# First version of a fused two-relation graph layer with residual and layer norm, written with explicit semaphores and two-slot rolled loops on five engines

A Trainium2 kernel in raw Bass, reviewed for correctness before it was run.

## The reference

~~~python
import numpy as np
import jax
import jax.numpy as jnp
def _softmax(x, axis=-1):
    return jax.nn.softmax(x, axis=axis)
def _gelu(x):
    return jax.nn.gelu(x, approximate=True)
def _silu(x):
    return jax.nn.silu(x)
def _sigmoid(x):
    return jax.nn.sigmoid(x)
def _layernorm(x, axis=-1, eps=1e-05):
    m = jnp.mean(x, axis=axis, keepdims=True)
    v = jnp.var(x, axis=axis, keepdims=True)
    return (x - m) / jnp.sqrt(v + eps)
def _scatter_add(tgt, idx, src, axis=0):
    return tgt.at[idx].add(src)
def _segment_sum(src, seg, n):
    return jax.ops.segment_sum(src, seg, n)
kernel_name = 'mk_adj_resnorm_d1_adj_r2_a66e38'
def setup_inputs(seed: int=0):
    np.random.seed(seed)
    _w = jnp.asarray
    def _rec_inputs():
        import jax
        import jax.numpy as jnp
        _gk = jax.random.key(seed)
        x = -0.0005963 + 1.001 * jax.random.normal(jax.random.fold_in(_gk, 1), (2048, 256), jnp.float32)
        _w = (1.0 + jnp.arange(2048, dtype=jnp.float32)) ** (-0.5)
        _w = _w / _w.mean()
        _pij = jnp.clip(0.0078125 * _w[:, None] * _w[None, :], 0.0, 1.0)
        _a = jax.random.uniform(jax.random.fold_in(_gk, 2), (2048, 2048)) < _pij
        _af = _a.astype(jnp.float32)
        adj = _af
        return (x, adj)
    x, adj = _rec_inputs()
    def _L0_gnn_setup():
        import jax, jax.numpy as jnp
        import numpy as np
        N = 3072
        D_IN = 256
        D_OUT = 256
        DENSITY = 0.005
        key = jax.random.key(seed)
        ks = jax.random.split(key, 12)
        x = jax.random.normal(ks[0], (N, D_IN), dtype=jnp.float32)
        adj_a = (jax.random.uniform(ks[1], (N, N)) < DENSITY).astype(jnp.float32)
        adj_b = (jax.random.uniform(ks[2], (N, N)) < DENSITY).astype(jnp.float32)
        W_sa = jax.random.normal(ks[3], (D_IN, D_OUT), dtype=jnp.float32) * (1.414 / np.sqrt(D_IN + D_OUT))
        a_sa = jax.random.normal(ks[4], (1, 2 * D_OUT), dtype=jnp.float32) * (1.414 / np.sqrt(1 + 2 * D_OUT))
        stdv = 1.0 / np.sqrt(D_OUT)
        W_gcnb = jax.random.uniform(ks[5], (D_IN, D_OUT), minval=-stdv, maxval=stdv, dtype=jnp.float32)
        b_gcnb = jax.random.uniform(ks[6], (D_OUT,), minval=-stdv, maxval=stdv, dtype=jnp.float32)
        s = 1.0 / np.sqrt(2 * D_IN)
        Wa = jax.random.uniform(ks[7], (1, 2 * D_IN), minval=-s, maxval=s, dtype=jnp.float32)
        ba = jax.random.uniform(ks[8], (1,), minval=-s, maxval=s, dtype=jnp.float32)
        Wb = jax.random.uniform(ks[9], (1, 2 * D_IN), minval=-s, maxval=s, dtype=jnp.float32)
        bb = jax.random.uniform(ks[10], (1,), minval=-s, maxval=s, dtype=jnp.float32)
        return {'x': x, 'adj_a': adj_a, 'adj_b': adj_b, 'W_sa': W_sa, 'a_sa': a_sa, 'W_gcnb': W_gcnb, 'b_gcnb': b_gcnb, 'Wa': Wa, 'ba': ba, 'Wb': Wb, 'bb': bb}
    _L0_gnn_all = _L0_gnn_setup()
    _L0_gnn_in = {k: v for k, v in _L0_gnn_all.items() if k in ('W_sa', 'a_sa', 'W_gcnb', 'b_gcnb', 'Wa', 'ba', 'Wb', 'bb')}
    del _L0_gnn_all
    return {'x': x, 'adj': adj, 'L0_gnn_W_sa': _L0_gnn_in['W_sa'], 'L0_gnn_a_sa': _L0_gnn_in['a_sa'], 'L0_gnn_W_gcnb': _L0_gnn_in['W_gcnb'], 'L0_gnn_b_gcnb': _L0_gnn_in['b_gcnb'], 'L0_gnn_Wa': _L0_gnn_in['Wa'], 'L0_gnn_ba': _L0_gnn_in['ba'], 'L0_gnn_Wb': _L0_gnn_in['Wb'], 'L0_gnn_bb': _L0_gnn_in['bb']}
def reference(x, adj, L0_gnn_W_sa, L0_gnn_a_sa, L0_gnn_W_gcnb, L0_gnn_b_gcnb, L0_gnn_Wa, L0_gnn_ba, L0_gnn_Wb, L0_gnn_bb):
    import jax
    import jax.numpy as jnp
    def _L0_gnn_ref(x, adj_a, adj_b, W_sa, a_sa, W_gcnb, b_gcnb, Wa, ba, Wb, bb):
        import jax, jax.numpy as jnp
        import numpy as np
        N = 3072
        D_IN = 256
        D_OUT = 256
        DENSITY = 0.005
        type_sum_a = adj_a @ x
        type_sum_b = adj_b @ x
        attn_a = jax.nn.sigmoid(jnp.concatenate([type_sum_a, x], axis=1) @ Wa.T + ba)
        attn_b = jax.nn.sigmoid(jnp.concatenate([type_sum_b, x], axis=1) @ Wb.T + bb)
        h = x @ W_sa
        Hd = h.shape[1]
        s_left = h @ a_sa[0, :Hd]
        s_right = h @ a_sa[0, Hd:]
        scores = s_left[:, None] + s_right[None, :]
        e = jnp.where(adj_a != 0, jnp.exp(-jax.nn.leaky_relu(scores, 0.01)), 0.0)
        attn = e / (jnp.sum(e, axis=1, keepdims=True) + 1e-05)
        x_a = attn @ h
        x_b = adj_b @ (x @ W_gcnb) + b_gcnb
        return jax.nn.sigmoid(attn_a * x_a + attn_b * x_b)
    x = _layernorm(x + _L0_gnn_ref(x, adj, adj, L0_gnn_W_sa, L0_gnn_a_sa, L0_gnn_W_gcnb, L0_gnn_b_gcnb, L0_gnn_Wa, L0_gnn_ba, L0_gnn_Wb, L0_gnn_bb), axis=-1)
    return x
_drawn_inputs = setup_inputs
def setup_inputs(seed=0):
    import zlib
    import numpy as np
    out = dict(_drawn_inputs(seed))
    spreads = {}
    factors = {'L0_gnn_a_sa': 3.375, 'L0_gnn_b_gcnb': 8.0, 'L0_gnn_Wa': 3.152}
    for name, (base, spread) in spreads.items():
        noise = np.random.default_rng([zlib.crc32(name.encode()), seed]).standard_normal(out[name].shape)
        drawn = base * np.exp(spread * noise) if base else spread * noise
        out[name] = jnp.asarray(drawn.astype(out[name].dtype))
    for name, factor in factors.items():
        out[name] = (out[name] * factor).astype(out[name].dtype)
    return out
~~~

## The kernel

A first version; none has passed the check yet.

The kernel computes the attention relation, the plain relation, both sigmoid gates, the residual and the layer norm in one pass, with projections resident in SBUF. The adjacency is encoded as fp8 1.0/2.0, transposed four columns to an fp32 word on TensorE, and decoded to a 0/1 mask. The score exponential is factored as `exp(-0.01 s) * min(1, exp(-0.99 s))`, so row and column factors move into `hD` and `coef`. Rolled loops with two slots in some buffers keep all engines busy, and every handoff is a monotone semaphore.

~~~python
import concourse.bass as bass
from concourse import mybir
from contextlib import ExitStack
def gated_two_relation_gnn_kernel(
    nc: bass.Bass,
    x: bass.AP,
    adj: bass.AP,
    W_sa: bass.AP,
    a_sa: bass.AP,
    W_g: bass.AP,
    b_g: bass.AP,
    Wa: bass.AP,
    ba: bass.AP,
    Wb: bass.AP,
    bb: bass.AP,
    out: bass.AP,
):
    fp32 = mybir.dt.float32
    f32r = mybir.dt.float32r
    fp8 = mybir.dt.float8e4
    ALU = mybir.AluOpType
    ACT = mybir.ActivationFunctionType
    AX = mybir.AxisListType
    P = 128
    N, D = x.shape
    NT = N // P
    NC = D // P
    PACK = 4
    NB = NT // PACK
    EW = D + 2
    MW = D + 2
    GW = D + 4
    SLOPE = 0.01
    EPS_DEN, EPS_LN = 1e-05, 1e-05
    x_v = x.rearrange("(b p q) d -> p b (q d)", b=NB, q=PACK)
    adj_v = adj.rearrange("(b p q) j -> b q p j", b=NB, q=PACK)
    out_v = out.rearrange("(b p q) d -> b q p d", b=NB, q=PACK)
    ctx = ExitStack()
    with ctx:
        def sb(name, shape, dt=fp32):
            return ctx.enter_context(nc.sbuf_tensor(name, shape, dt))
        def pb(name):
            return ctx.enter_context(nc.psum_tensor(name, [P, 512], fp32))
        def sem(name):
            return ctx.enter_context(nc.semaphore(name))
        xs = sb("xs", [P, NT, D])
        wsa = sb("wsa", [P, NC, EW])
        wg = sb("wg", [P, NC, GW])
        a_bc = sb("a_bc", [P, 2, D])
        bg_bc = sb("bg_bc", [P, D])
        gate_bias = sb("gate_bias", [P, 2])
        adj_in = sb("adj_in", [P, 2, N])
        ident = sb("ident", [P, P])
        ones = sb("ones", [P, P])
        eps = sb("eps", [P, 1])
        minus_half = sb("minus_half", [P, 1])
        x_slot = sb("x_slot", [P, 2, D])
        xT = sb("xT", [P, 2, NC, P])
        hD = sb("hD", [P, NT, EW])
        xw_hi = sb("xw_hi", [P, NT, MW], f32r)
        xw_lo = sb("xw_lo", [P, NT, MW], f32r)
        s_rl = sb("s_rl", [P, NT, 2])
        dc = sb("dc", [P, NT, 2])
        gate_own = sb("gate_own", [P, NT, 2])
        wprod = sb("wprod", [P, D])
        sl_sq = sb("sl_sq", [P, 2, P])
        sl_bc = sb("sl_bc", [P, NT, P])
        mask8 = sb("mask8", [P, 2, N], fp8)
        maskT = sb("maskT", [P, 2, NT, P], f32r)
        su = sb("su", [P, NT, P])
        sg = sb("sg", [P, NT, P])
        eT = sb("eT", [P, 2, NT, P])
        gz = sb("gz", [P, 2])
        gt = sb("gt", [P, 2])
        gate = sb("gate", [P, 2])
        den = sb("den", [P, 1])
        rden = sb("rden", [P, 1])
        coef = sb("coef", [P, 1])
        xb_bias = sb("xb_bias", [P, D])
        xb_gated = sb("xb_gated", [P, D])
        mix = sb("mix", [P, D])
        tmix = sb("tmix", [P, D])
        res = sb("res", [P, D])
        stats = sb("stats", [P, 6])
        mean_var = sb("mean_var", [P, 2])
        var_eps = sb("var_eps", [P, 1])
        rstd = sb("rstd", [P, 1])
        y = sb("y", [P, 2, D])
        pT = [pb("pT0"), pb("pT1")]
        pE = [pb("pE0"), pb("pE1")]
        pM = [pb("pM0"), pb("pM1")]
        pS = [pb("pS0"), pb("pS1")]
        x_in = [sem(f"x_in{b}") for b in range(NB)]
        w_in = sem("w_in")
        small_in = sem("small_in")
        adj_arrived = [sem("adj_arrived0"), sem("adj_arrived1")]
        zeros_set = sem("zeros_set")
        const = sem("const")
        wprod_done = sem("wprod_done")
        wcol_done = sem("wcol_done")
        x_slot_full = sem("x_slot_full")
        xT_made = sem("xT_made")
        xT_copied = sem("xT_copied")
        proj_done = sem("proj_done")
        dc_done = sem("dc_done")
        hi_done = sem("hi_done")
        sq_done = sem("sq_done")
        pE_read = sem("pE_read")
        pM_read = sem("pM_read")
        hD_col_done = sem("hD_col_done")
        slT_made = sem("slT_made")
        sl_bc_done = sem("sl_bc_done")
        encoded = sem("encoded")
        maskT_made = sem("maskT_made")
        decoded = sem("decoded")
        su_done = sem("su_done")
        sg_done = sem("sg_done")
        eT_done = sem("eT_done")
        sums_done = sem("sums_done")
        gz_done = sem("gz_done")
        gt_done = sem("gt_done")
        gate_done = sem("gate_done")
        den_done = sem("den_done")
        rden_done = sem("rden_done")
        coef_done = sem("coef_done")
        xb_bias_done = sem("xb_bias_done")
        xb_gated_done = sem("xb_gated_done")
        mix_done = sem("mix_done")
        tmix_done = sem("tmix_done")
        res_done = sem("res_done")
        stats_done = sem("stats_done")
        var_done = sem("var_done")
        var_eps_done = sem("var_eps_done")
        rstd_done = sem("rstd_done")
        y_done = sem("y_done")
        y_out = [sem("y_out0"), sem("y_out1")]
        block = ctx.enter_context(nc.Block())
        def steps(eng, first, last, body):
            pairs = (last - first) // 2
            if pairs > 1:
                with eng.Fori(0, pairs) as r:
                    for t in (first, first + 1):
                        body(r * 2 + t, t % 2, r + t // 2)
            else:
                for t in range(first, first + 2 * pairs):
                    body(t, t % 2, t // 2)
            if (last - first) % 2:
                body(last - 1, (last - 1) % 2, (last - 1) // 2)
        def from_tile(t, n):
            return not isinstance(t, int) or t >= n
        @block.sync
        def _(sp):
            for b in range(NB):
                sp.dma_start(xs[:, PACK * b:PACK * (b + 1), :].rearrange("p q d -> p (q d)"),
                             x_v[:, b, :]).then_inc(x_in[b], 16)
            def load(b, q):
                sp.dma_start(adj_in[:, q % 2, :], adj_v[b, q]).then_inc(adj_arrived[q % 2], 16)
            def store(b, q):
                sp.wait_ge(y_done, b * PACK + (q + 1))
                sp.dma_start(out_v[b, q], y[:, q % 2, :]).then_inc(y_out[q % 2], 16)
            load(0, 0)
            load(0, 1)
            for q in range(2, PACK):
                sp.wait_ge(encoded, q - 1)
                load(0, q)
            with sp.Fori(0, NB - 1) as b:
                for q in range(PACK):
                    sp.wait_ge(encoded, b * PACK + (q + PACK - 1))
                    load(b + 1, q)
                    store(b, q)
            for q in range(PACK):
                store(NB - 1, q)
            for slot in range(2):
                sp.wait_ge(y_out[slot], 16 * (NT // 2))
        @block.gpsimd
        def _(pool):
            nc.gpsimd.memset(ident[:], 0.0).then_inc(zeros_set, 1)
            pool.wait_ge(zeros_set, 1)
            nc.gpsimd.affine_select(out=ident[:], in_=ident[:], compare_op=ALU.not_equal, fill=1.0,
                                    base=0, pattern=[[-1, P]], channel_multiplier=1).then_inc(const, 1)
            nc.gpsimd.memset(ones[:], 1.0).then_inc(const, 1)
            nc.gpsimd.memset(eps[:], EPS_LN).then_inc(const, 1)
            nc.gpsimd.memset(minus_half[:], -0.5).then_inc(const, 1)
            nc.gpsimd.memset(hD[:, :, D + 1], 0.0).then_inc(const, 1)
            def fill_slot(k, slot, _):
                if from_tile(k, 2):
                    pool.wait_ge(xT_made, k - 1)
                nc.gpsimd.tensor_copy(x_slot[:, slot, :], xs[:, k, :]).then_inc(x_slot_full, 1)
            for b in range(NB):
                pool.wait_ge(x_in[b], 16)
                if b == 0:
                    fill_slot(0, 0, 0)
                    fill_slot(1, 1, 0)
                    steps(pool, 2, PACK, fill_slot)
                else:
                    steps(pool, PACK * b, PACK * (b + 1), fill_slot)
            def inverse_deviation(t, *_):
                pool.wait_ge(var_done, t + 1)
                nc.gpsimd.tensor_tensor(var_eps[:], mean_var[:, 1:2], eps[:], ALU.add).then_inc(var_eps_done, 1)
                pool.wait_ge(var_eps_done, t + 1)
                nc.gpsimd.tensor_tensor(rstd[:], var_eps[:], minus_half[:], ALU.pow).then_inc(rstd_done, 1)
            pool.wait_ge(const, 5)
            steps(pool, 0, NT, inverse_deviation)
        @block.scalar
        def _(act):
            act.dma_start(wsa[:, :, 0:D], W_sa.rearrange("(c p) n -> p c n", p=P)).then_inc(w_in, 16)
            act.dma_start(a_bc[:].rearrange("p s n -> p (s n)"), a_sa.to_broadcast([P, 2 * D])).then_inc(w_in, 16)
            act.dma_start(wg[:, :, 0:D], W_g.rearrange("(c p) n -> p c n", p=P)).then_inc(w_in, 16)
            with nc.allow_non_contiguous_dma(reason="columns of 128 weights"):
                for n, w in enumerate((Wa, Wb)):
                    for half in range(2):
                        col = D + 2 * half + n
                        act.dma_start(wg[:, :, col], w[0, half * D:(half + 1) * D].rearrange("(c p) -> p c", p=P)
                                      ).then_inc(w_in, 16)
            act.dma_start(bg_bc[:], b_g.rearrange("(o n) -> o n", o=1).to_broadcast([P, D])).then_inc(small_in, 16)
            act.dma_start(gate_bias[:, 0:1], ba.rearrange("(o n) -> o n", o=1).to_broadcast([P, 1])).then_inc(small_in, 16)
            act.dma_start(gate_bias[:, 1:2], bb.rearrange("(o n) -> o n", o=1).to_broadcast([P, 1])).then_inc(small_in, 16)
            def projected(k, slot, _):
                act.wait_ge(proj_done, k + 1)
                nc.scalar.activation(dc[:, k, :], pE[slot][:, D:D + 2], ACT.Exp, scale=-SLOPE).then_inc(dc_done, 1)
                nc.scalar.activation(xw_hi[:, k, :], pM[slot][:, 0:MW], ACT.Copy).then_inc(hi_done, 1)
            def keep_sl(k, slot, _):
                act.wait_ge(slT_made, k + 1)
                nc.scalar.activation(sl_bc[:, k, :], pS[slot][:, 0:P], ACT.Copy).then_inc(sl_bc_done, 1)
            def projected_and_keep(k, slot, half):
                projected(k, slot, half)
                keep_sl(k - 1, 1 - slot, half)
            projected(0, 0, 0)
            steps(act, 1, NT, projected_and_keep)
            keep_sl(NT - 1, 1, 0)
            def decode(t, slot):
                act.wait_ge(maskT_made, t + 1)
                if from_tile(t, 2):
                    act.wait_ge(sums_done, t - 1)
                nc.scalar.activation(
                    maskT[:, slot].rearrange("p (b q) i -> p b q i", q=PACK),
                    pT[slot][:, :].bitcast(fp8).rearrange("p (b i q) -> p b q i", b=NB, q=PACK),
                    ACT.Copy, bias=-1.0).then_inc(decoded, 1)
            def exponentials(t):
                act.wait_ge(su_done, t + 1)
                if from_tile(t, 1):
                    act.wait_ge(eT_done, t)
                nc.scalar.activation(sg[:].rearrange("p k i -> p (k i)"), su[:].rearrange("p k i -> p (k i)"),
                                     ACT.Exp, scale=SLOPE - 1.0).then_inc(sg_done, 1)
            def gates(t):
                act.wait_ge(gz_done, t + 1)
                nc.scalar.activation(gt[:], gz[:], ACT.Tanh, scale=0.5).then_inc(gt_done, 1)
            def squash(t):
                act.wait_ge(mix_done, t + 1)
                nc.scalar.activation(tmix[:], mix[:], ACT.Tanh, scale=0.5).then_inc(tmix_done, 1)
            decode(0, 0)
            exponentials(0)
            decode(1, 1)
            exponentials(1)
            def beside_sums(t, slot, _):
                decode(t + 1, 1 - slot)
                gates(t - 1)
                exponentials(t + 1)
                squash(t - 1)
            steps(act, 1, NT - 1, beside_sums)
            for t in (NT - 2, NT - 1):
                gates(t)
                squash(t)
        @block.vector
        def _(dve):
            dve.wait_ge(w_in, 16 * 7)
            n = 0
            for c in range(NC):
                for side, col in ((1, D), (0, D + 1)):
                    nc.vector.tensor_tensor(wprod[:], wsa[:, c, 0:D], a_bc[:, side, :], ALU.mult).then_inc(wprod_done, 1)
                    n += 1
                    dve.wait_ge(wprod_done, n)
                    nc.vector.reduce_sum(wsa[:, c, col:col + 1], wprod[:], axis=AX.X).then_inc(wcol_done, 1)
            def copy_xT(k, slot):
                dve.wait_ge(xT_made, k + 1)
                if from_tile(k, 2):
                    dve.wait_ge(proj_done, k - 1)
                nc.vector.tensor_copy(xT[:, slot].rearrange("p c i -> p (c i)"), pT[slot][:, 0:D]).then_inc(xT_copied, 1)
            def projected(k, slot):
                dve.wait_ge(dc_done, k + 1)
                if from_tile(k, 2):
                    dve.wait_ge(slT_made, k - 1)
                nc.vector.tensor_scalar(sl_sq[:, slot, :], ones[:], pE[slot][:, D + 1:D + 2], None,
                                        ALU.mult).then_inc(sq_done, 1)
                nc.vector.tensor_scalar(hD[:, k, 0:D], pE[slot][:, 0:D], dc[:, k, 0:1], None, ALU.mult)
                nc.vector.tensor_copy(s_rl[:, k, :], pE[slot][:, D:D + 2]).then_inc(pE_read, 1)
                dve.wait_ge(hi_done, k + 1)
                nc.vector.tensor_tensor(xw_lo[:, k, :], pM[slot][:, 0:MW], xw_hi[:, k, :].bitcast(fp32), ALU.subtract)
                nc.vector.tensor_tensor(gate_own[:, k, :], pM[slot][:, MW:GW], gate_bias[:], ALU.add).then_inc(pM_read, 1)
            def copy_and_projected(k, slot, _):
                copy_xT(k + 1, 1 - slot)
                projected(k, slot)
            def encode(t, slot, half):
                dve.wait_ge(adj_arrived[slot], half * 16 + 16)
                if from_tile(t, 2):
                    dve.wait_ge(maskT_made, t - 1)
                nc.vector.tensor_scalar(mask8[:, slot, :], adj_in[:, slot, :], 0.0, 1.0,
                                        ALU.not_equal, ALU.add, saturate=False).then_inc(encoded, 1)
            dve.wait_ge(const, 5)
            dve.wait_ge(small_in, 48)
            copy_xT(0, 0)
            steps(dve, 0, NT // 2, copy_and_projected)
            encode(0, 0, 0)
            steps(dve, NT // 2, NT - 1, copy_and_projected)
            encode(1, 1, 0)
            projected(NT - 1, 1)
            nc.vector.tensor_copy(hD[:, :, D], dc[:, :, 0]).then_inc(hD_col_done, 1)
            dve.wait_ge(pE_read, NT)
            dve.wait_ge(pM_read, NT)
            dve.wait_ge(sl_bc_done, NT)
            def add_s(t):
                if from_tile(t, 1):
                    dve.wait_ge(sg_done, t)
                nc.vector.tensor_tensor(su[:], sl_bc[:, t, :].unsqueeze(1).to_broadcast([P, NT, P]),
                                        s_rl[:, :, 0].unsqueeze(2).to_broadcast([P, NT, P]), ALU.add).then_inc(su_done, 1)
            def weigh(t, slot):
                dve.wait_ge(sg_done, t + 1)
                dve.wait_ge(decoded, t + 1)
                if from_tile(t, 2):
                    dve.wait_ge(sums_done, t - 1)
                flat = "p k i -> p (k i)"
                nc.vector.scalar_tensor_tensor(eT[:, slot].rearrange(flat), sg[:].rearrange(flat), 1.0,
                                               maskT[:, slot].bitcast(fp32).rearrange(flat),
                                               ALU.min, ALU.mult).then_inc(eT_done, 1)
            def gate_logits(t, slot):
                dve.wait_ge(sums_done, t + 1)
                nc.vector.tensor_tensor(gz[:], pM[slot][:, D:D + 2], gate_own[:, t, :], ALU.add).then_inc(gz_done, 1)
                nc.vector.tensor_scalar(den[:], pE[slot][:, D:D + 1], dc[:, t, 1:2], EPS_DEN,
                                        ALU.mult, ALU.add).then_inc(den_done, 1)
                dve.wait_ge(den_done, t + 1)
                nc.vector.reciprocal(rden[:], den[:]).then_inc(rden_done, 1)
            def mix_sums(t, slot):
                dve.wait_ge(gt_done, t + 1)
                nc.vector.tensor_scalar(gate[:], gt[:], 0.5, 0.5, ALU.mult, ALU.add).then_inc(gate_done, 1)
                dve.wait_ge(gate_done, t + 1)
                dve.wait_ge(rden_done, t + 1)
                nc.vector.tensor_scalar(coef[:], gate[:, 0:1], dc[:, t, 1:2], rden[:, 0:1],
                                        ALU.mult, ALU.mult).then_inc(coef_done, 1)
                nc.vector.tensor_scalar(xb_bias[:], bg_bc[:], gate[:, 1:2], None, ALU.mult).then_inc(xb_bias_done, 1)
                dve.wait_ge(xb_bias_done, t + 1)
                nc.vector.scalar_tensor_tensor(xb_gated[:], pM[slot][:, 0:D], gate[:, 1:2], xb_bias[:],
                                               ALU.mult, ALU.add).then_inc(xb_gated_done, 1)
                dve.wait_ge(coef_done, t + 1)
                dve.wait_ge(xb_gated_done, t + 1)
                nc.vector.scalar_tensor_tensor(mix[:], pE[slot][:, 0:D], coef[:, 0:1], xb_gated[:],
                                               ALU.mult, ALU.add).then_inc(mix_done, 1)
            def residual(t):
                dve.wait_ge(tmix_done, t + 1)
                nc.vector.scalar_tensor_tensor(res[:], tmix[:], 0.5, xs[:, t, :], ALU.mult, ALU.add).then_inc(res_done, 1)
                dve.wait_ge(res_done, t + 1)
                nc.vector.bn_stats(stats[:], res[:]).then_inc(stats_done, 1)
                dve.wait_ge(stats_done, t + 1)
                nc.vector.bn_aggr(mean_var[:], stats[:]).then_inc(var_done, 1)
            def normalise(t, slot, half):
                dve.wait_ge(rstd_done, t + 1)
                if from_tile(t, 2):
                    dve.wait_ge(y_out[slot], half * 16)
                nc.vector.tensor_scalar(y[:, slot, :], res[:], mean_var[:, 0:1], rstd[:, 0:1],
                                        ALU.subtract, ALU.mult).then_inc(y_done, 1)
            add_s(0)
            weigh(0, 0)
            add_s(1)
            encode(2, 0, 1)
            weigh(1, 1)
            def beside_sums(t, slot, half, last_y=True):
                add_s(t + 1)
                gate_logits(t - 1, 1 - slot)
                if not isinstance(t, int) or t + 2 < NT:
                    encode(t + 2, slot, half + 1)
                mix_sums(t - 1, 1 - slot)
                weigh(t + 1, 1 - slot)
                residual(t - 1)
                normalise(t - 1, 1 - slot, half if slot else half - 1)
            beside_sums(1, 1, 0)
            steps(dve, 2, NT - 2, beside_sums)
            beside_sums(NT - 2, 0, NT // 2 - 1)
            for t in (NT - 2, NT - 1):
                gate_logits(t, t % 2)
                mix_sums(t, t % 2)
                residual(t)
                normalise(t, t % 2, t // 2)
        @block.tensor
        def _(pe):
            def transpose_x(k, slot):
                pe.wait_ge(x_slot_full, k + 1)
                if from_tile(k, 2):
                    pe.wait_ge(xT_copied, k - 1)
                for c in range(NC):
                    last = nc.tensor.transpose(pT[slot][:, c * P:(c + 1) * P], x_slot[:, slot, c * P:(c + 1) * P], ident[:])
                last.then_inc(xT_made, 1)
            def project(k, slot):
                pe.wait_ge(xT_copied, k + 1)
                if from_tile(k, 2):
                    pe.wait_ge(pE_read, k - 1)
                    pe.wait_ge(pM_read, k - 1)
                for c in range(NC):
                    nc.tensor.matmul(pE[slot][:, 0:EW], xT[:, slot, c, :], wsa[:, c, :], start=c == 0, stop=c == NC - 1)
                for c in range(NC):
                    last = nc.tensor.matmul(pM[slot][:, 0:GW], xT[:, slot, c, :], wg[:, c, :],
                                            start=c == 0, stop=c == NC - 1)
                last.then_inc(proj_done, 1)
            def transpose_sl(k, slot):
                pe.wait_ge(sq_done, k + 1)
                if from_tile(k, 2):
                    pe.wait_ge(sl_bc_done, k - 1)
                nc.tensor.transpose(pS[slot][:, 0:P], sl_sq[:, slot, :], ident[:]).then_inc(slT_made, 1)
            def all_three(k, slot, _):
                transpose_x(k + 1, 1 - slot)
                project(k, slot)
                transpose_sl(k - 1, 1 - slot)
            pe.wait_ge(const, 5)
            transpose_x(0, 0)
            transpose_x(1, 1)
            pe.wait_ge(w_in, 16 * 7)
            pe.wait_ge(wcol_done, 2 * NC)
            project(0, 0)
            steps(pe, 1, NT - 1, all_three)
            project(NT - 1, 1)
            transpose_sl(NT - 2, 0)
            transpose_sl(NT - 1, 1)
            def transpose_mask(t, slot):
                pe.wait_ge(encoded, t + 1)
                if from_tile(t, 2):
                    pe.wait_ge(decoded, t - 1)
                words = mask8[:, slot, :].bitcast(fp32)
                for b in range(NB):
                    last = nc.tensor.transpose(pT[slot][:, b * P:(b + 1) * P], words[:, b * P:(b + 1) * P], ident[:])
                last.then_inc(maskT_made, 1)
            def sums(t, slot):
                pe.wait_ge(decoded, t + 1)
                pe.wait_ge(eT_done, t + 1)
                if from_tile(t, 2):
                    pe.wait_ge(mix_done, t - 1)
                for k in range(NT):
                    ends = dict(start=k == 0, stop=k == NT - 1)
                    nc.tensor.matmul(pE[slot][:, 0:EW], eT[:, slot, k, :], hD[:, k, :], **ends)
                    nc.tensor.matmul(pM[slot][:, 0:MW], maskT[:, slot, k, :], xw_hi[:, k, :], start=k == 0, stop=False)
                    last = nc.tensor.matmul(pM[slot][:, 0:MW], maskT[:, slot, k, :], xw_lo[:, k, :],
                                            start=False, stop=k == NT - 1)
                last.then_inc(sums_done, 1)
            pe.wait_ge(xT_copied, NT)
            transpose_mask(0, 0)
            transpose_mask(1, 1)
            pe.wait_ge(hD_col_done, 1)
            pe.wait_ge(hi_done, NT)
            pe.wait_ge(pM_read, NT)
            sums(0, 0)
            def transposes_and_sums(t, slot, _):
                transpose_mask(t + 1, 1 - slot)
                sums(t, slot)
            steps(pe, 1, NT - 1, transposes_and_sums)
            sums(NT - 1, 1)
_INS = ['x', 'adj', 'L0_gnn_W_sa', 'L0_gnn_a_sa', 'L0_gnn_W_gcnb', 'L0_gnn_b_gcnb', 'L0_gnn_Wa', 'L0_gnn_ba',
        'L0_gnn_Wb', 'L0_gnn_bb']
_OUT_SHAPE, _OUT_DTYPE = (2048, 256), 'float32'
def kernel(**inputs):
    import numpy as _np
    import concourse.bacc as _bacc
    from concourse import mybir as _mybir
    from concourse.bass_utils import run_bass_kernel_spmd as _run
    nc = _bacc.Bacc("TRN2", target_bir_lowering=False, num_devices=1)
    arrays, args = {}, []
    for name in _INS:
        a = _np.ascontiguousarray(inputs[name])
        arrays[f"in_{name}_dram"] = a
        args.append(nc.dram_tensor(f"in_{name}_dram", a.shape, _mybir.dt.from_np(a.dtype), kind="ExternalInput").ap())
    args.append(nc.dram_tensor("out_dram", _OUT_SHAPE, _mybir.dt.from_np(_np.dtype(_OUT_DTYPE)),
                               kind="ExternalOutput").ap())
    gated_two_relation_gnn_kernel(nc, *args)
    r = _run(nc, [arrays], core_ids=[0])
    return r.results[0]["out_dram"]
~~~

## The check

The check is the build for the chip, then a run in the instruction-level simulator with its race detector on. The run must end, and the outputs must be finite and agree with the reference within bounds. The ways it can end:

A. it passes
B. a data race: two accesses to the same memory (SBUF, PSUM or DRAM) that nothing orders, a PSUM bank conflict among them
C. a semaphore race: a wait that different increments can meet, or an increment or clear that is not ordered with a wait and can change what the wait sees
D. deadlock or hang: instructions wait on each other for ever, whether the build finds the cycle, the simulator stops, or the run times out
E. NaN or inf turns up in an output or on the way
F. wrong values: finite, but they differ from the reference by more than the check allows
G. a read of memory that was never written or still holds another tile's data, or an access out of bounds
H. the build refuses the kernel: no space, an operand or instruction that the hardware rules do not allow, or a check of the builder such as low-precision accumulation
I. the chip stops the program with an error

## The review, before the run

**Layout and algebra (safe).** Tile k=4b+q holds rows 512b+4p+q. Word 128b+i of the encoded mask packs columns 512b+4i+0..3, so the decode's `"p (b i q) -> p b q i"` gives the same column order as `xs` and `hD`. Bytes are 0x38 or 0x40, so every transposed word is a finite normal fp32.
- `pE` column D is s_right and column D+1 is s_left, matching `((1, D), (0, D + 1))`.
- Gate columns D and D+1 multiply the neighbour sum; D+2 and D+3 multiply x.
- The +0.5 dropped from the outer sigmoid cancels in the layer norm.
- Scores have a standard deviation near 5, so the Exp cannot overflow.

**Space (safe).** SBUF use is about 162 KiB per partition. The eight PSUM tensors take one bank each, and the widest matmul output is 260 fp32.

**Initialisation (safe).** `hD` column D+1 is memset, column D is copied after `dc_done` reaches 16, and the two extra `wsa` columns are guarded by `wcol_done` 4. `w_in` counts 7×16, `small_in` 48, `const` 5.

**PSUM (safe).**
- DVE reads `pE` only after `dc_done`, and `pM` only after `hi_done`. `pE_read` and `pM_read` therefore cover ScalarE's reads too, and `project` waits for both.
- In the second phase `sums` waits for `mix_done >= t-1`.
- `pT` passes between phases on `pe.wait_ge(xT_copied, NT)`.
- The `pE` and `pM` accumulation groups lie in different banks.

**DMA reuse (safe).** Loading tile 4(b+1)+q waits for `encoded >= 4b+q+3`, which is tile t-2 encoded. `normalise` waits for 16·(t//2) on its `y_out` slot. At most one transfer per slot semaphore is in flight.

**Same-engine order.** Read-after-write pairs on DVE and GpSimd have waits (`den_done`, `gate_done`, `res_done`, `var_eps_done`). `wprod` is rewritten directly after `reduce_sum` reads it, a write-after-read that in-order execution covers. The `hD` and `xw_lo` writes carry no increment and rely on the later instruction that posts `pE_read` or `pM_read`.

**Second-phase progress (safe).** At step t, DVE needs `sums_done >= t`, `gt_done >= t` and `decoded >= t+2`. ScalarE and TensorE can supply each from work already issued. `encode(15)` falls at t=13, and the tail handles tiles 14 and 15.

**First trips of the rolled loops (least trusted).** `from_tile` returns True for any non-integer t, so a guarded wait inside `Fori` also runs on the first trip.
- Most thresholds are then 0 or more: `project` gets k-1=0, `copy_xT(k+1)` gets 0, `normalise` gets 0.
- In `steps(dve, 0, NT // 2, copy_and_projected)`, k=2r. `dve.wait_ge(slT_made, k - 1)` asks for -1 at r=0.
- In `steps(pe, 1, NT - 1, all_three)`, `transpose_sl(k - 1, ...)` reaches `pe.wait_ge(sl_bc_done, k - 1)` with its own k=0. That is -1 again.

GpSimd's `fill_slot` would have had the same -1, but there tiles 0 and 1 are peeled under `if b == 0`. The s_left path has no such peel.

If the wait compares the register as unsigned, the threshold is 2^32-1. DVE would then stop before its first `sq_done`, `pE_read` and `pM_read`. TensorE would stop in `transpose_sl(0)` on its own -1 wait or for lack of `sq_done`, and ScalarE would stop waiting for `slT_made`. If the comparison is signed, both waits pass at once and nothing else found here breaks. No line of the kernel settles which holds.

**Builder risks.** These are `ALU.pow` as a GpSimd `tensor_tensor`, `saturate=False`, and pointer scalars at loop-dependent offsets (`dc[:, k, 0:1]`). Float32r operands are produced as float32r and have even widths.

Chances: A 36, B 6, C 1, D 41, E 1, F 4, G 1, H 9, I 1.

Forecast: D

## The result

The version failed with a data race.

~~~text
RaceCondition: Single-core race (core 0)
WRITE(wprod) without proper synchronization with prior op READ(wprod) which is DVE instruction #2, but this WRITE is only synchronized with DVE instructions through #1.
Prior Instruction I-421 : DVE TensorReduce wait:S[wprod_done]>=1 out=[dt.float32@wsa_set+256:[[516, 128], [1, 1]]] in=[dt.float32@wprod_set:[[256, 128], [1, 256]]] op=AluOpType.add axis=AxisListType.X  update:S[wcol_done]++1
Current Instruction I-422 : DVE TensorTensor out=[dt.float32@wprod_set:[[256, 128], [1, 256]]] in=[dt.float32@wsa_set:[[516, 128], [1, 256]], dt.float32@a_bc_set:[[512, 128], [1, 256]]] op=AluOpType.mult  update:S[wprod_done]++1
~~~

## The repair

A later version passed the same check. Against the failing version:

~~~diff
--- before.py
+++ after.py
@@ -17,7 +17,7 @@
 ):
     fp32 = mybir.dt.float32
     f32r = mybir.dt.float32r
-    fp8 = mybir.dt.float8e4
+    u8 = mybir.dt.uint8
     ALU = mybir.AluOpType
     ACT = mybir.ActivationFunctionType
     AX = mybir.AxisListType
@@ -62,10 +62,10 @@
         s_rl = sb("s_rl", [P, NT, 2])
         dc = sb("dc", [P, NT, 2])
         gate_own = sb("gate_own", [P, NT, 2])
-        wprod = sb("wprod", [P, D])
+        wprod = sb("wprod", [P, 2 * NC, D])
         sl_sq = sb("sl_sq", [P, 2, P])
         sl_bc = sb("sl_bc", [P, NT, P])
-        mask8 = sb("mask8", [P, 2, N], fp8)
+        mask8 = sb("mask8", [P, 2, N], u8)
         maskT = sb("maskT", [P, 2, NT, P], f32r)
         su = sb("su", [P, NT, P])
         sg = sb("sg", [P, NT, P])
@@ -234,7 +234,7 @@
                     act.wait_ge(sums_done, t - 1)
                 nc.scalar.activation(
                     maskT[:, slot].rearrange("p (b q) i -> p b q i", q=PACK),
-                    pT[slot][:, :].bitcast(fp8).rearrange("p (b i q) -> p b q i", b=NB, q=PACK),
+                    pT[slot][:, :].bitcast(u8).rearrange("p (b i q) -> p b q i", b=NB, q=PACK),
                     ACT.Copy, bias=-1.0).then_inc(decoded, 1)
             def exponentials(t):
                 act.wait_ge(su_done, t + 1)
@@ -267,10 +267,10 @@
             n = 0
             for c in range(NC):
                 for side, col in ((1, D), (0, D + 1)):
-                    nc.vector.tensor_tensor(wprod[:], wsa[:, c, 0:D], a_bc[:, side, :], ALU.mult).then_inc(wprod_done, 1)
+                    nc.vector.tensor_tensor(wprod[:, n, :], wsa[:, c, 0:D], a_bc[:, side, :], ALU.mult).then_inc(wprod_done, 1)
                     n += 1
                     dve.wait_ge(wprod_done, n)
-                    nc.vector.reduce_sum(wsa[:, c, col:col + 1], wprod[:], axis=AX.X).then_inc(wcol_done, 1)
+                    nc.vector.reduce_sum(wsa[:, c, col:col + 1], wprod[:, n - 1, :], axis=AX.X).then_inc(wcol_done, 1)
             def copy_xT(k, slot):
                 dve.wait_ge(xT_made, k + 1)
                 if from_tile(k, 2):
@@ -295,11 +295,13 @@
                 if from_tile(t, 2):
                     dve.wait_ge(maskT_made, t - 1)
                 nc.vector.tensor_scalar(mask8[:, slot, :], adj_in[:, slot, :], 0.0, 1.0,
-                                        ALU.not_equal, ALU.add, saturate=False).then_inc(encoded, 1)
+                                        ALU.not_equal, ALU.add).then_inc(encoded, 1)
             dve.wait_ge(const, 5)
             dve.wait_ge(small_in, 48)
             copy_xT(0, 0)
-            steps(dve, 0, NT // 2, copy_and_projected)
+            copy_and_projected(0, 0, 0)
+            copy_and_projected(1, 1, 0)
+            steps(dve, 2, NT // 2, copy_and_projected)
             encode(0, 0, 0)
             steps(dve, NT // 2, NT - 1, copy_and_projected)
             encode(1, 1, 0)
@@ -349,7 +351,7 @@
                 nc.vector.scalar_tensor_tensor(res[:], tmix[:], 0.5, xs[:, t, :], ALU.mult, ALU.add).then_inc(res_done, 1)
                 dve.wait_ge(res_done, t + 1)
                 nc.vector.bn_stats(stats[:], res[:]).then_inc(stats_done, 1)
-                dve.wait_ge(stats_done, t + 1)
+            def variance(t):
                 nc.vector.bn_aggr(mean_var[:], stats[:]).then_inc(var_done, 1)
             def normalise(t, slot, half):
                 dve.wait_ge(rstd_done, t + 1)
@@ -362,22 +364,29 @@
             add_s(1)
             encode(2, 0, 1)
             weigh(1, 1)
-            def beside_sums(t, slot, half, last_y=True):
+            def beside_sums(t, slot, half):
                 add_s(t + 1)
+                if from_tile(t, 2):
+                    normalise(t - 2, slot, half - 1)
                 gate_logits(t - 1, 1 - slot)
+                mix_sums(t - 1, 1 - slot)
                 if not isinstance(t, int) or t + 2 < NT:
                     encode(t + 2, slot, half + 1)
-                mix_sums(t - 1, 1 - slot)
+                residual(t - 1)
+                dve.wait_ge(stats_done, t)
                 weigh(t + 1, 1 - slot)
-                residual(t - 1)
-                normalise(t - 1, 1 - slot, half if slot else half - 1)
-            beside_sums(1, 1, 0)
-            steps(dve, 2, NT - 2, beside_sums)
+                variance(t - 1)
+            for t in (1, 2, 3):
+                beside_sums(t, t % 2, t // 2)
+            steps(dve, 4, NT - 2, beside_sums)
             beside_sums(NT - 2, 0, NT // 2 - 1)
+            normalise(NT - 3, 1, NT // 2 - 2)
             for t in (NT - 2, NT - 1):
                 gate_logits(t, t % 2)
                 mix_sums(t, t % 2)
                 residual(t)
+                dve.wait_ge(stats_done, t + 1)
+                variance(t)
                 normalise(t, t % 2, t // 2)
         @block.tensor
         def _(pe):
@@ -414,7 +423,9 @@
             pe.wait_ge(w_in, 16 * 7)
             pe.wait_ge(wcol_done, 2 * NC)
             project(0, 0)
-            steps(pe, 1, NT - 1, all_three)
+            all_three(1, 1, 0)
+            all_three(2, 0, 1)
+            steps(pe, 3, NT - 1, all_three)
             project(NT - 1, 1)
             transpose_sl(NT - 2, 0)
             transpose_sl(NT - 1, 1)
~~~

## Which parts matter

Each of these was run through the same check:

- only the part of the repair at lines 270 to 298 (from `nc.vector.tensor_tensor(wprod[:], wsa[:, c, 0:D], a_bc[:, side, :], AL`) of the failing version: was refused by the build ("IndexError: too many indices for AP: access pattern is 2-dimensional, but 3 were indexed /   line 469, in kernel: gated_two_relation_gnn_kernel(nc, *args) /   line 264, in gated_two_relation_gnn_kernel: @block.vector")
- only the part of the repair at lines 302 to 302 (from `steps(dve, 0, NT // 2, copy_and_projected)`) of the failing version: failed with a data race, as before
- only the part of the repair at lines 352 to 377 (from `dve.wait_ge(stats_done, t + 1)`) of the failing version: failed with a data race, as before
- the repair without its part at lines 270 to 298 (from `nc.vector.tensor_tensor(wprod[:], wsa[:, c, 0:D], a_bc[:, side, :], AL`) of the failing version: was refused by the build ("AssertionError: tensor_tensor free size mismatch: AP[0] has 1024 elements per partition, AP[1] has 256 elements per partition /   line 480, in kernel: gated_two_relation_gnn_kernel(nc, *args) /   line 264, in gated_two_relation_gnn_kernel: @block.vector")

## Why

**The fault.** `wprod` is a single `[P, D]` buffer. Four passes of the same straight-line loop on VectorE use it. Each pass is three steps:
- `nc.vector.tensor_tensor(wprod[:], ...)` writes all of it and posts `wprod_done`;
- `dve.wait_ge(wprod_done, n)` waits for that product;
- `nc.vector.reduce_sum(wsa[:, c, col:col + 1], wprod[:], axis=AX.X)` reads it and posts `wcol_done`.

The wait orders the read after the write of its own pass. No wait orders the next pass's write after this read; only program order stands between them. The reduction itself posts only `wcol_done`, and VectorE never waits on that. The only wait on it is `pe.wait_ge(wcol_done, 2 * NC)`, on TensorE.

**How the message comes about.** The operands place the two instructions.
- The prior one, I-421, writes `wsa_set+256`. That is column D of c=0, so it is the reduction of the first pass.
- The current one, I-422, reads `a_bc_set` with no offset, which is side 0, and `wsa_set` with no offset, which is c=0. It is the multiply of the second pass.

Count VectorE instructions: #1 is the first multiply, #2 the first reduction, and the second multiply comes next. The last wait VectorE has passed is `wprod_done` >= 1, met by #1. I-422 is therefore "only synchronized with DVE instructions through #1", while the read it overwrites is #2.

The same pair recurs at each later pass boundary, so the four passes have three such boundaries. The report names the first.

**What removes it.** Two places in the repair belong together.
- The declaration becomes `sb("wprod", [P, 2 * NC, D])`, which gives 4 slices.
- The loop writes `wprod[:, n, :]` before `n += 1` and reads `wprod[:, n - 1, :]` after it, which is the same slice.

Each pass now owns its bytes, so no later pass writes what an earlier one reads. The wait on `wprod_done` still orders each read after its own write. This removes the shared memory and does not merely quiet the checker.

**What the part runs decide.** The peeled VectorE trips alone (line 302) and the reordering of the sums loop alone (lines 352 to 377) both still failed with the data race. Neither touches `wprod`.

The two refusals show only that the halves of the `wprod` change depend on each other.
- With indices but the old declaration, the access pattern has 2 dimensions and 3 are indexed.
- With the new declaration but `wprod[:]`, one operand has 4 × 256 = 1024 elements per partition against 256.

**Unrelated to this race.** These are the uint8 mask, the dropped `saturate=False`, the peeled trips on VectorE and TensorE, and the split of `variance` from `residual` with the reordering of `beside_sums`.

**What is not settled.** The declaration and the two indexed lines were never run without the rest of the repair. Whether the failing version holds a second fault behind this one is therefore open. The two thresholds of -1 are one candidate, and the peeling removes them: VectorE's loop then starts at k=2 and asks for 1, and TensorE's starts at k=3 and also asks for 1. No run shows what a wait for -1 does.

A smaller cure would keep one buffer and make VectorE wait for `wcol_done` to reach the number of reductions issued so far before each new multiply (not run).

## On a chip

Nothing shown settles this. The Trainium skill's page "VectorE: DVE Perf Modes" reports stale data, with no semaphore between the two, for a same-engine read after a write. It gives no measurement for a write after a read, so harm on the chip is possible but not shown, and the checker's objection is what is known.

## The review in hindsight

The review found the exact pair and let it go: "`wprod` is rewritten directly after `reduce_sum` reads it, a write-after-read that in-order execution covers." That in-order issue orders the two for the race detector was assumed, and no line was given for it. Two things in the code pointed the other way. The kernel waits on its own engine for nearly every read after a write, including `dve.wait_ge(wprod_done, n)` in this loop. And `wcol_done` is posted by every reduction yet waited on only by TensorE. Naming the semaphore value VectorE holds at the second multiply gives `wprod_done` 1, which is the multiply and not the reduction.

The weight went to the -1 thresholds instead. On VectorE that wait comes after the `wprod` loop in code order. On TensorE it comes after the wait for `wcol_done` to reach 4. Even if those waits do hang, the race stands ahead of both. The review's judgement that the `hD` and `xw_lo` writes may rely on the later `pE_read` and `pM_read` increments fits the passing version, which keeps them.

## What to carry to other kernels

With explicit semaphores, a scratch buffer reused on one engine needs its write after a read ordered too, because program order did not satisfy the race detector here. For each rewrite by a compute instruction, name the latest instruction of that engine whose completion the waits and explicit drains passed so far establish, directly or through another engine, then check that an earlier reader on the same compute engine is at or before that instruction. For a reader that is a DMA, a wait for the full count of its own semaphore orders the rewrite. If the check fails, wait on the reader's own semaphore or give each pass its own slice; the version with slices passed.
